# A change to a kernel

A Trainium2 kernel in raw Bass. Each change is traced through the code before it is run; then its result is given, and at the end why.

## The inputs

The reference program's inputs, by name, type and shape:

~~~text
x: float32 [8, 128, 256]
ctx_2048: float32 [8, 128, 256]
L0_attn_Wq: float32 [2048, 256]
L0_attn_Wk: float32 [512, 256]
L0_attn_Wv: float32 [512, 256]
L0_attn_Wo: float32 [256, 2048]
L0_xattn_ssm_kernel: float32 [16, 256]
L0_xattn_D: float32 [16]
L0_ffn_W_gate: float32 [16, 256]
L0_ffn_W_qkv: float32 [768, 256]
~~~

## The kernel

This version passes the check below. Parts that the changes do not touch are left out, as marked.

~~~python
import concourse.bass as bass
from concourse import mybir
from contextlib import ExitStack
FP32 = mybir.dt.float32
BF16 = mybir.dt.bfloat16
FP32R = mybir.dt.float32r
ALU = mybir.AluOpType
ACT = mybir.ActivationFunctionType
AX = mybir.AxisListType
P = 128
NB = 8
D = 256
C = D // P
NG = 4
HG = 4
NH = NG * HG
NS = 2
BH = NB // NS
TOK = BH * P
UNITS = NG * NS
XH = 16
HD = 8
NPAIR = HD * (HD + 1) // 2
PAIR_AT = [sum(HD - e for e in range(d)) for d in range(HD)]
FH = 16
FD = 16
FB = P // FD
FC = 4
CW = FC * FD
YW = 32
GROUP = 32
EPS = 1e-5
CONV = 4
COLS = ["K", "Q0", "Q1", "Q2", "Q3", "V"]
FRONT = ["K", "Q0", "Q1", "Q2", "Q3", "V", "C0"]
BODY = ["K", "Q0", "Q1", "Q2", "Q3", "C1", "C2", "C3", "C0", "V"]
LAST = ["C1", "C2", "C3"]
ROPED = ["K", "Q0", "Q1", "Q2", "Q3"]
def decoder_kernel(nc, xt_d, x_d, wqkv_d, wo_d, toep_d, dcoef_d, ctx_d, wf_d, cos_d, sin_d, ident_d,
                   anti_d, causal_d, ties_d, out_d):
    ctx = ExitStack()
    with ctx:
        def sb(name, shape, dt=FP32):
            return ctx.enter_context(nc.sbuf_tensor(name, shape, dt))
        def sem(name):
            return ctx.enter_context(nc.semaphore(name))
# ... lines 47 to 86 left out
        rstd1 = sb("rstd1", [P, NB])
        stats_of = [sb(f"stats{n}", [P, 6]) for n in (2, 3)]
        mean_var_of = [sb(f"mean_var{n}", [P, 2]) for n in (2, 3)]
        var_eps1 = sb("var_eps1", [P, NB])
        var_eps_of = [sb(f"var_eps{n}", [P, 1]) for n in (2, 3)]
        rstd_of = [sb(f"rstd{n}", [P, 1]) for n in (2, 3)]
# ... lines 93 to 117 left out
        bank = [ctx.enter_context(nc.psum_tensor(f"bank{i}", [P, 512], FP32)) for i in range(8)]
# ... lines 119 to 143 left out
        mask_done = sem("mask_done")
# ... lines 145 to 167 left out
        acc_done = sem("acc_done")
        ln1 = [sem(f"ln1_{n}") for n in ("stats", "aggr", "eps", "rstd", "out")]
        ln2 = [sem(f"ln2_{n}") for n in ("sum", "stats", "aggr", "eps", "rstd", "out")]
        ln3 = [sem(f"ln3_{n}") for n in ("sum", "stats", "aggr", "eps", "rstd", "out")]
        x1T_done = sem("x1T_done")
        qmix_done = sem("qmix_done")
# ... lines 174 to 178 left out
        x2copy_done = sem("x2copy_done")
# ... lines 180 to 207 left out
        def proj_count(u, i):
            return len(FRONT) + len(BODY) * u + i + 1
        def item_bank(i):
            return proj_bank[(len(FRONT) + i) % 2]
        def rope_count(u_next, name):
            return len(ROPED) * u_next + ROPED.index(name) + 1
        def rope_parity(j_next, name):
            return (len(ROPED) * j_next + ROPED.index(name)) % 2
        def two_back(eng, done, n, k):
            if k >= 2:
                eng.wait_ge(done, 4 * n + k - 1)
        def at_least(eng, done, n, back):
            if not (isinstance(n, int) and n < back):
                eng.wait_ge(done, n - back + 1)
        block = ctx.enter_context(nc.Block())
        def phase_a(eng, unit):
            for v in range(NG - 1):
                unit(v, 0, True, True)
                unit(v, 1, True, True)
            unit(NG - 1, 0, True, False)
            unit(NG - 1, 1, False, False)
        def phase_b(seq):
            for b in range(NB):
                seq(b, b % 2)
        NEAR, FAR = range(0, HD // 2), range(HD // 2, HD)
        def pair_products(eng, b, j, distances):
            q = qmix[:, j, :].rearrange("p (a i) -> p a i", i=HD)
            pr = prod[:, j, :, :, :].rearrange("p a j i -> p a (j i)")
            y = y36[:, b, :, :, :].rearrange("p c h n -> p (c h) n")
            for d in distances:
                at, n = PAIR_AT[d], HD - d
                last = eng.tensor_tensor(pr[:, :, d * HD:d * HD + (n - 1) * (HD + 1) + 1:HD + 1],
                                         y[:, :, at:at + n], q[:, :, 0:n], ALU.mult)
                if d:
                    last = eng.tensor_tensor(pr[:, :, d:d + (n - 1) * (HD + 1) + 1:HD + 1],
                                             y[:, :, at:at + n], q[:, :, d:HD], ALU.mult)
            return last
        @block.sync
        def _(sp):
            def load_toep(u, j):
                if not (isinstance(u, int) and u <= 1):
                    sp.wait_ge(proj_done, proj_count(u - 2, BODY.index("C3")))
                sp.dma_start(toep[:, j, :, :], toep_d[:, bass.ds(2 * u, 2), :]).then_inc(in_toep[j], 16)
            sp.dma_start(x_raw[:, :, :], xt_d[:, 0, :, :]).then_inc(in_xt, 16)
            sp.dma_start(cos[:, :], cos_d).then_inc(in_trig, 16)
            sp.dma_start(sin[:, :], sin_d).then_inc(in_trig, 16)
            sp.dma_start(ctxT[:, :, :, :], ctx_d).then_inc(in_ctx, 16)
            load_toep(0, 0)
            sp.dma_start(dcoef[:, :], dcoef_d).then_inc(in_skip, 16)
            sp.dma_start(anti[:, :], anti_d).then_inc(in_skip, 16)
            sp.dma_start(ident[:, :], ident_d).then_inc(in_ident, 16)
            sp.wait_ge(x_lo_done, 1)
            sp.dma_start(x_raw[:, :, :], xt_d[:, 1, :, :]).then_inc(in_xt, 16)
            sp.dma_start(wo_raw[:, :, :], wo_d[:, 0:HG, :]).then_inc(in_wo, 16)
            load_toep(1, 1)
            sp.dma_start(x[:, :, :], x_d).then_inc(in_x, 16)
            for v in range(NG - 1):
                sp.wait_ge(w_lo_done, 2 * v + 2)
                sp.dma_start(w_raw[:, :, :], wqkv_d[:, v + 1, :, :]).then_inc(in_w, 16)
                sp.wait_ge(wo_lo_done, v + 1)
                sp.dma_start(wo_raw[:, :, :], wo_d[:, bass.ds(HG * v + HG, HG), :]).then_inc(in_wo, 16)
                load_toep(2 * v + 2, 0)
                load_toep(2 * v + 3, 1)
            sp.dma_start(wf[:, :, :], wf_d).then_inc(in_ffn, 16)
            sp.dma_start(causal_raw[:, :], causal_d).then_inc(in_ffn, 16)
            sp.dma_start(ties[:, :], ties_d).then_inc(in_ffn, 16)
            for b in range(NB):
                sp.wait_ge(ln3[5], b + 1)
                sp.dma_start(out_d[b, :, :], x[:, b, :]).then_inc(stored, 16)
            sp.wait_ge(stored, 16 * NB)
        @block.tensor
        def _(pe):
# ... lines 280 to 290 left out
            def v_turn(u_next, out):
                pe.wait_ge(vT_done, u_next + 1)
                for b in range(BH):
                    last = pe.transpose(out[:, b * P:(b + 1) * P], vT[:, b * P:(b + 1) * P], ident[:, :])
                last.then_inc(v_turned, 1)
# ... lines 296 to 345 left out
            def unit(v, j, has_next, has_more):
# ... lines 347 to 383 left out
                def output(k):
                    t = 4 * u + k
                    if k == 0:
                        pe.wait_ge(wo_lo_done, v + 1)
                    pe.wait_ge(head_lo_done, t + 1)
                    for h in range(HG):
                        for n, (hp, wp) in enumerate(((head_hi, wo_hi), (head_hi, wo_lo),
                                                      (head_lo, wo_hi))):
                            last = pe.matmul(acc_bank[k // 2][:, (k % 2) * D:(k % 2 + 1) * D],
                                             hp[:, k % 2, h * P:(h + 1) * P], wp[:, 4 * v + h, :],
                                             start=(h + n == 0), stop=(h == HG - 1 and n == 2))
                    last.then_inc(wo_done, 1)
                if not has_next:
# ... lines 397 to 403 left out
                    scores(u, j, 3)
                    pe.wait_ge(conv_done, CONV * UNITS)
                    x1_turn(0, 0)
                    output(0)
# ... lines 408 to 442 left out
                turn(3)
                output(2)
                values(3)
                item("V")
                scores(u + 1, 1 - j, 1)
                v_turn(u + 1, item_bank(BODY.index("V")))
                output(3)
            def x1_turn(b, j):
                pe.wait_ge(ln1[4], b + 1)
                if isinstance(b, int) and b == 1:
                    pe.wait_ge(qmix_done, 1)
                else:
                    at_least(pe, x2copy_done, b, 2)
                for c in range(C):
                    last = pe.transpose(mix_bank[:, c * P:(c + 1) * P], x[:, b, c * P:(c + 1) * P],
                                        ident[:, :])
                last.then_inc(x1T_done, 1)
            def mix_turn(b, j):
                pe.wait_ge(mixT_done, b + 1)
                pe.wait_ge(qmix_done, NB if isinstance(b, int) and b == NB - 1 else b + 2)
                for c in range(C):
                    last = pe.transpose(mix_bank[:, c * P:(c + 1) * P], mixT[:, j, c * P:(c + 1) * P],
                                        ident[:, :])
                last.then_inc(mix_done, 1)
            def x2_turn(b, j):
                pe.wait_ge(ln2[5], b + 1)
                for c in range(C):
                    last = pe.transpose(mix_bank[:, c * P:(c + 1) * P], x[:, b, c * P:(c + 1) * P],
                                        ident[:, :])
                last.then_inc(x2T_done, 1)
            def gate_project(b, j):
                pe.wait_ge(x2copy_done, b + 1)
                at_least(pe, kblock_done, b, 1)
                for c in range(C):
                    last = pe.matmul(tf_bank[:, D:D + FH], x2T[:, j, c * P:(c + 1) * P],
                                     wf[:, c, 3 * D:3 * D + FH], start=(c == 0), stop=(c == C - 1))
                last.then_inc(gate_mm_done, 1)
            def kv_project(b, j, c):
                if c == 0:
                    at_least(pe, masked_done, b, 1)
                    at_least(pe, ynorm_done, b, 3)
                last = pe.matmul(kvf_bank[:, :], x2T[:, j, c * P:(c + 1) * P], wf[:, c, D:3 * D],
                                 start=(c == 0), stop=(c == C - 1))
                if c == C - 1:
                    last.then_inc(kvf_done, 1)
            def query_project(b, j):
                pe.wait_ge(gate_done, b + 1)
                for n in range(C):
                    for c in range(C):
                        last = pe.matmul(tf_bank[:, n * P:(n + 1) * P], wf[:, c, n * P:(n + 1) * P],
                                         x2T[:, j, c * P:(c + 1) * P], start=(c == 0), stop=(c == C - 1))
                last.then_inc(qT_done, 1)
            def key_turn(b):
                pe.wait_ge(krep_done, b + 1)
                pe.wait_ge(qf_done, b + 1)
                for e in range(2):
                    last = pe.transpose(tf_bank[:, e * P:(e + 1) * P], krep[:, e * P:(e + 1) * P], ident[:, :])
                last.then_inc(ksT_done, 1)
            def fscores(b, j, pair):
                if pair == 0:
                    pe.wait_ge(kblock_done, b + 1)
                if 4 * b + 2 * pair > 1:
                    pe.wait_ge(fexp_done, 4 * b + 2 * pair - 1)
                both = (2 * pair, 2 * pair + 1)
                bank_of = [fscore_bank[(4 * b + c) % 3] for c in range(FC)]
                for c in both:
                    pe.matmul(bank_of[c][:, :].rearrange("p (h k) -> p h k", k=P), identb[:, :],
                              causal[:, :].unsqueeze(1).to_broadcast([P, 4, P]), start=True, stop=False)
                for n in range(C):
                    for c in both:
                        rows = slice(c * GROUP, (c + 1) * GROUP)
                        last = pe.matmul(bank_of[c][:, n * D:(n + 1) * D], qf[rows, j, n, :],
                                         kblock[rows, j, :], start=False, stop=(n == C - 1),
                                         tile_position=(c * GROUP, 0))
                        if n == C - 1:
                            last.then_inc(fscores_done, 1)
            def fturn(b, c):
                pe.wait_ge(fexp_done, 4 * b + c + 1)
                at_least(pe, fptcopy_done, 4 * b + c, 1)
                for h in range(4):
                    last = pe.transpose(fprobT_bank[:, h * P:(h + 1) * P],
                                        prob[:, c % 2, h * P:(h + 1) * P], ident[:, :])
                last.then_inc(fpt_done, 1)
            def fvalues(b, c):
                pe.wait_ge(fptcopy_done, 4 * b + c + 1)
                if c == 0:
                    pe.wait_ge(vext_done, b + 1)
                    at_least(pe, yT_copied, b, 1)
                for h in range(4):
                    last = pe.matmul(y_bank[h * YW:(h + 1) * YW, c * P:(c + 1) * P], vext[:, b, :],
                                     probT[:, c % 2, h * P:(h + 1) * P], start=True, stop=True,
                                     tile_position=(0, h * YW))
                if c == FC - 1:
                    last.then_inc(yT_done, 1)
            def y_turn(b):
                pe.wait_ge(yT_copied, b + 1)
                pe.wait_ge(masked_done, min(b + 3, NB))
                at_least(pe, ynorm_done, b, 1)
                for c in range(FC):
                    last = pe.transpose(kvf_bank[:, c * P:(c + 1) * P], yT[:, c * P:(c + 1) * P],
                                        ident[:, :])
                last.then_inc(y_done, 1)
            phase_a(pe, unit)
            pe.wait_ge(acc_done, 2 * UNITS - 1)
            kv_project(0, 0, 0)
            kv_project(0, 0, 1)
            query_project(0, 0)
            mix_turn(1, 1)
            key_turn(0)
            x2_turn(1, 1)
            x1_turn(3, 1)
            gate_project(1, 1)
            pe.wait_ge(mask_done, 1)
            pe.wait_ge(acc_done, 2 * UNITS)
            fscores(0, 0, 0)
            kv_project(1, 1, 0)
            kv_project(1, 1, 1)
            query_project(1, 1)
            mix_turn(2, 0)
            def seq(b, j):
                fturn(b, 0)
                fscores(b, j, 1)
                if b:
                    fvalues(b - 1, 3)
                fturn(b, 1)
                if b + 1 < NB:
                    key_turn(b + 1)
                fvalues(b, 0)
                if b:
                    y_turn(b - 1)
                if b + 2 < NB:
                    x2_turn(b + 2, j)
                if b + 1 < NB:
                    fscores(b + 1, 1 - j, 0)
                fturn(b, 2)
                fvalues(b, 1)
                if b + 4 < NB:
                    x1_turn(b + 4, j)
                if b + 2 < NB:
                    gate_project(b + 2, j)
                    kv_project(b + 2, j, 0)
                fturn(b, 3)
                fvalues(b, 2)
                if b + 2 < NB:
                    kv_project(b + 2, j, 1)
                if b + 3 < NB:
                    mix_turn(b + 3, 1 - j)
                if b + 2 < NB:
                    query_project(b + 2, j)
            phase_b(seq)
            fvalues(NB - 1, 3)
            y_turn(NB - 1)
        @block.scalar
        def _(act):
            act.dma_start(w_raw[:, :, 0:3 * P], wqkv_d[:, 0, :, 0:3 * P]).then_inc(in_w_first, 16)
            act.dma_start(w_raw[:, :, 3 * P:], wqkv_d[:, 0, :, 3 * P:]).then_inc(in_w, 16)
            def split_w(g, part, uses):
                if g == 0 and part == 0:
                    act.wait_ge(in_w_first, 16)
                elif g == 0 or part == 0:
                    act.wait_ge(in_w, 16 * g + 16)
# ... lines 604 to 607 left out
            def split_wo(g):
                act.wait_ge(in_wo, 16 * g + 16)
                act.copy(wo_hi[:, bass.ds(HG * g, HG), :], wo_raw[:, :, :]).then_inc(wo_hi_done, 1)
# ... lines 611 to 622 left out
            def copy_vT(bank_in, count):
                act.wait_ge(proj_done, count)
                act.copy(vT[:, :], bank_in[:, :]).then_inc(vT_done, 1)
            def copy_v(u_next, j_next, bank_in):
                act.wait_ge(v_turned, u_next + 1)
                act.copy(v_tok[:, j_next, :], bank_in[:, :]).then_inc(v_done, 1)
            def conv_copy(j, i, h, bank_in, count):
                act.wait_ge(proj_done, count)
                act.copy(y36[:, :, i % 2, h, :],
                         bank_in[:, 0:NB * NPAIR].rearrange("p (b n) -> p b n", b=NB)
                         ).then_inc(conv_done, 1)
# ... lines 634 to 654 left out
            def unit(v, j, has_next, has_more):
                u = 2 * v + j
                items = BODY if has_next else LAST
                def item(name):
                    if name not in items:
                        return
                    at = items.index(name)
                    if name == "V":
                        copy_vT(item_bank(at), proj_count(u, at))
                    elif name == "C0":
                        conv_copy(1 - j, 0, 4 * v + 2 * j + 2, item_bank(at), proj_count(u, at))
                    elif name[0] == "C":
                        i = int(name[1])
                        conv_copy(j, i, 4 * v + 2 * j + i // 2, item_bank(at), proj_count(u, at))
                    else:
                        rotate(u + 1, j + 1, name, item_bank(at), proj_count(u, at))
                def head_copy(k):
                    t = 4 * u + k
                    act.wait_ge(pv_done, t + 1)
                    two_back(act, wo_done, u, k)
                    act.copy(head_hi[:, k % 2, :], headT_bank[:, :]).then_inc(head_hi_done, 1)
                if not has_next:
                    item("C1")
                    item("C2")
                    item("C3")
                    head_copy(0)
                    exps(u, 2)
                    mix_query(0, 0)
                    exps(u, 3)
                    head_copy(1)
                    mix_query(1, 1)
                    head_copy(2)
                    head_copy(3)
                    return
                item("K")
                item("Q0")
                head_copy(0)
                item("Q1")
                exps(u, 2)
                item("Q2")
                item("Q3")
                head_copy(1)
                item("C1")
                exps(u, 3)
                item("C2")
                if j == 0 and has_more:
                    split_w(v + 1, 0, proj_count(u, BODY.index("Q1")))
                item("C3")
                head_copy(2)
                exps(u + 1, 0)
                item("C0")
                if j == 1:
                    split_wo(v + 1)
                head_copy(3)
                item("V")
                if j == 0 and has_more:
                    split_w(v + 1, 1, proj_count(u, BODY.index("V")))
                copy_v(u + 1, 1 - j, item_bank(BODY.index("V")))
                exps(u + 1, 1)
            def mix_query(b, j):
                act.wait_ge(x1T_done, b + 1)
                at_least(act, prod_done, b, 2)
                act.copy(qmix[:, j, :], mix_bank[:, 0:D]).then_inc(qmix_done, 1)
            def x2_copy(b, j):
                act.wait_ge(x2T_done, b + 1)
                act.copy(x2T[:, j, :], mix_bank[:, 0:D]).then_inc(x2copy_done, 1)
            def gate_copy(b):
                act.wait_ge(gate_mm_done, b + 1)
                at_least(act, chosen_done, b, 1)
                act.mul(gate[:, :], tf_bank[:, D:D + FH], -1.0).then_inc(gate_done, 1)
            def query_copy(b, j):
                act.wait_ge(qT_done, b + 1)
                act.mul(w_raw[:, j, 0:D], tf_bank[:, 0:D], FD ** -0.5).then_inc(qf_done, 1)
            def gate_exp(b):
                act.wait_ge(gneg_done, b + 1)
                at_least(act, gprob_done, b, 1)
                act.activation(gexp[:, :], gate[:, :], ACT.Exp, bias=gneg[:, 0:1], scale=-1.0,
                               accum_out=gsum[:, 0:1]).then_inc(gexp_done, 1)
            def key_copy(b, j):
                act.wait_ge(ksT_done, b + 1)
                act.copy(kblock[:, j, :], tf_bank[:, 0:D]).then_inc(kblock_done, 1)
            def values_in(b):
                act.wait_ge(shared_done, b + 1)
                act.wait_ge(gprob_done, b + 1)
                act.wait_ge(const_set, 1)
                act.activation(vext[:, b, 0:FD], kv_shared[:, 1, :], ACT.Copy,
                               scale=gprob[:, 0:1]).then_inc(vext_done, 1)
            def fexps(b, c):
                act.wait_ge(fmax_done, 4 * b + c + 1)
                at_least(act, fpt_done, 4 * b + c, 2)
                scored = fscore_bank[(4 * b + c) % 3]
                for h in range(4):
                    last = act.activation(prob[:, c % 2, h * P:(h + 1) * P], scored[:, h * P:(h + 1) * P],
                                          ACT.Exp, bias=fneg_max[:, c, h:h + 1])
                last.then_inc(fexp_done, 1)
            def fprob_copy(b, c):
                act.wait_ge(fpt_done, 4 * b + c + 1)
                act.copy(probT[:, c % 2, :], fprobT_bank[:, :]).then_inc(fptcopy_done, 1)
            def yT_copy(b):
                act.wait_ge(yT_done, b + 1)
                at_least(act, y_done, b, 1)
                act.copy(yT, y_bank[:, :]).then_inc(yT_copied, 1)
            phase_a(act, unit)
            x2_copy(0, 0)
            gate_copy(0)
            mix_query(2, 0)
            gate_exp(0)
            query_copy(0, 0)
            key_copy(0, 0)
            x2_copy(1, 1)
            mix_query(3, 1)
            gate_copy(1)
            values_in(0)
            gate_exp(1)
            fexps(0, 0)
            query_copy(1, 1)
            values_in(1)
            def seq(b, j):
                if b:
                    fprob_copy(b - 1, 3)
                fexps(b, 1)
                fprob_copy(b, 0)
                if b + 1 < NB:
                    key_copy(b + 1, 1 - j)
                if b:
                    yT_copy(b - 1)
                fexps(b, 2)
                fprob_copy(b, 1)
                if b + 2 < NB:
                    x2_copy(b + 2, j)
                fexps(b, 3)
                fprob_copy(b, 2)
                if b + 4 < NB:
                    mix_query(b + 4, j)
                if b + 2 < NB:
                    gate_copy(b + 2)
                if b + 1 < NB:
                    fexps(b + 1, 0)
                if b + 2 < NB:
                    gate_exp(b + 2)
                    query_copy(b + 2, j)
                    values_in(b + 2)
            phase_b(seq)
            fprob_copy(NB - 1, 3)
            yT_copy(NB - 1)
        @block.vector
        def _(dve):
            def take_cos(u_next, j_next, name, bank_in):
                r, par = rope_count(u_next, name), rope_parity(j_next, name)
                dve.wait_ge(rot_done, r)
                if not (isinstance(r, int) and r <= 2):
                    dve.wait_ge(rope_done, r - 2)
                dve.tensor_tensor(t_cos[:, par, :].rearrange("p (b t) -> p b t", b=BH),
                                  bank_in[:, :].rearrange("p (b t) -> p b t", b=BH),
                                  cos[:, :].unsqueeze(1).to_broadcast([P, BH, P]),
                                  ALU.mult).then_inc(cos_done, 1)
# ... lines 811 to 824 left out
            def split_lo(lo, raw, hi, hi_ready, count, done):
                dve.wait_ge(hi_ready, count)
                dve.tensor_tensor(lo, raw, hi.bitcast(FP32), ALU.subtract).then_inc(done, 1)
            def split_w(g, part):
                cols = slice(part * 3 * P, (part + 1) * 3 * P)
                split_lo(w_lo[:, :, cols], w_raw[:, :, cols], w_hi[:, :, cols], w_hi_done,
                         2 * g + part + 1, w_lo_done)
# ... lines 832 to 849 left out
            def row_max(u, k):
                t = 4 * u + k
                dve.wait_ge(scores_done, t + 1)
                dve.tensor_reduce(neg_max[:, k % 2, :],
                                  score_bank[k % 2][:, :].rearrange("p (h k) -> p h k", h=HG),
                                  axis=AX.X, op=ALU.max, negate=True).then_inc(max_done, 1)
            def invert(u, k):
                t = 4 * u + k
                dve.wait_ge(exp_done, t + 1)
                dve.reciprocal(rden[:, k % 2, :], den[:, k % 2, :]).then_inc(rden_done, 1)
# ... lines 860 to 866 left out
                def cos_item(name):
                    take_cos(u + 1, j + 1, name, item_bank(BODY.index(name)))
                def add_item(name):
                    add_sin(u + 1, j + 1, name)
                def prob_copy(k):
                    t = 4 * u + k
                    dve.wait_ge(pt_done, t + 1)
                    two_back(dve, pv_done, u, k)
                    dve.tensor_copy(probT[:, k % 2, :], probT_bank[:, :]).then_inc(ptcopy_done, 1)
# ... lines 876 to 956 left out
            def first_stats(s):
                dve.wait_ge(acc_done, 2 * (UNITS - 1 + s))
                for i in range(BH):
                    last = dve.bn_stats(stats[:, i, :], x[:, s * BH + i, :])
                last.then_inc(ln1[0], 1)
                dve.wait_ge(ln1[0], s + 1)
                for i in range(BH):
                    last = dve.bn_aggr(mean_var1[:, s * BH + i, :], stats[:, i, :])
                last.then_inc(ln1[1], 1)
                dve.wait_ge(ln1[1], s + 1)
                dve.tensor_scalar(var_eps1[:, s * BH:(s + 1) * BH], mean_var1[:, s * BH:(s + 1) * BH, 1],
                                  EPS, None, ALU.add).then_inc(ln1[2], 1)
            def first_apply(b, j):
                dve.wait_ge(ln1[3], b // BH + 1 if isinstance(b, int) else NS)
                dve.tensor_scalar(x[:, b, :], x[:, b, :], mean_var1[:, b, 0:1], rstd1[:, bass.ds(b, 1)],
                                  ALU.subtract, ALU.mult).then_inc(ln1[4], 1)
            def norm_stats(n, ln, b, src):
                dve.wait_ge(ln[0], b + 1)
                dve.bn_stats(stats_of[n][:, :], src).then_inc(ln[1], 1)
            def norm_aggr(n, ln, b):
                dve.wait_ge(ln[1], b + 1)
                dve.memset(carrier[:, n:n + 1], 0.0)
                dve.bn_aggr(mean_var_of[n][:, :], stats_of[n][:, :]).then_inc(ln[2], 1)
            def norm_eps(n, ln, b):
                dve.wait_ge(ln[2], b + 1)
                dve.tensor_scalar(var_eps_of[n][:, :], mean_var_of[n][:, 1:2], EPS, None, ALU.add
                                  ).then_inc(ln[3], 1)
            def norm_apply(n, ln, b, src, out):
                dve.wait_ge(ln[4], b + 1)
                dve.tensor_scalar(out, src, mean_var_of[n][:, 0:1], rstd_of[n][:, 0:1],
                                  ALU.subtract, ALU.mult).then_inc(ln[5], 1)
            def second_apply(b, j):
                norm_apply(0, ln2, b, x[:, b, :], x[:, b, :])
            def mix_sum(b, j):
                dve.wait_ge(prod_done, b + 1)
                at_least(dve, mix_done, b, 2)
                dve.tensor_reduce(mixT[:, j, :], prod[:, j, :, :, :], axis=AX.X, op=ALU.add
                                  ).then_inc(mixT_done, 1)
            def add_mix(b, j):
                dve.wait_ge(mix_done, b + 1)
                dve.wait_ge(ln1[4], b + 1)
                dve.tensor_tensor(x[:, b, :], mix_bank[:, 0:D], x[:, b, :], ALU.add).then_inc(ln2[0], 1)
            def mix_norm(b, j):
                add_mix(b, j)
                norm_stats(0, ln2, b, x[:, b, :])
                norm_aggr(0, ln2, b)
                norm_eps(0, ln2, b)
                second_apply(b, j)
            def gating(b):
                dve.wait_ge(gate_done, b + 1)
                at_least(dve, gexp_done, b, 1)
                dve.tensor_reduce(gneg[:, 0:1], gate[:, :], axis=AX.X, op=ALU.min).then_inc(gneg_done, 1)
                dve.wait_ge(gneg_done, b + 1)
                dve.scalar_tensor_tensor(gscore[:, :], gate[:, :], gneg[:, 0:1], ties[:, :],
                                         ALU.is_equal, ALU.mult).then_inc(gscore_done, 1)
                dve.wait_ge(gscore_done, b + 1)
                dve.tensor_reduce(gbest[:, 0:1], gscore[:, :], axis=AX.X, op=ALU.max
                                  ).then_inc(gbest_done, 1)
                dve.wait_ge(gbest_done, b + 1)
                dve.tensor_scalar(chosen[:, :], gscore[:, :], gbest[:, 0:1], None, ALU.is_equal
                                  ).then_inc(chosen_done, 1)
            kz = krep[:, :].rearrange("p (n x) -> p n x", x=P + FD)[:, :, 0:P].rearrange(
                "p n (g x) -> p n g x", x=2 * FD)[:, :, :, 0:FD]
            def share(b):
                dve.wait_ge(chosen_done, b + 1)
                dve.wait_ge(kvf_done, b + 1)
                dve.tensor_tensor(kv_masked[:, :, :, :],
                                  kvf_bank[:, :].rearrange("p (n d h) -> p n d h", n=2, h=FH),
                                  chosen[:, :].unsqueeze(1).unsqueeze(2).to_broadcast([P, 2, FD, FH]),
                                  ALU.mult).then_inc(masked_done, 1)
                dve.wait_ge(gexp_done, b + 1)
                at_least(dve, vext_done, b, 1)
                dve.reciprocal(gprob[:, 0:1], gsum[:, 0:1]).then_inc(gprob_done, 1)
                dve.wait_ge(masked_done, b + 1)
                dve.tensor_reduce(kv_shared[:, :, :], kv_masked[:, :, :, :], axis=AX.X, op=ALU.add).then_inc(shared_done, 1)
                dve.wait_ge(shared_done, b + 1)
                at_least(dve, ksT_done, b, 1)
                dve.tensor_copy(kz, kv_shared[:, 0, :].unsqueeze(1).unsqueeze(1).to_broadcast([P, 2, FC, FD])
                                ).then_inc(krep_done, 1)
            def frow_max(b, c):
                dve.wait_ge(fscores_done, 4 * b + c + 1)
                dve.tensor_reduce(fneg_max[:, c, :],
                                  fscore_bank[(4 * b + c) % 3][:, :].rearrange("p (h k) -> p h k", h=4),
                                  axis=AX.X, op=ALU.max, negate=True).then_inc(fmax_done, 1)
            y = kvf_bank[:, :].rearrange("p (h d) -> p h d", h=FH)
            def y_flat(b):
                return ynorm[b % 2][:, :, :].rearrange("p h d -> p (h d)")
            def y_invert(b):
                dve.wait_ge(y_done, b + 1)
                dve.reciprocal(yden[:, :], y[:, :, FD]).then_inc(yden_done, 1)
            def y_scale(b):
                dve.wait_ge(yden_done, b + 1)
                dve.tensor_tensor(ynorm[b % 2][:, :, :], y[:, :, 0:FD],
                                  yden[:, :].unsqueeze(2).to_broadcast([P, FH, FD]), ALU.mult
                                  ).then_inc(ynorm_done, 1)
            phase_a(dve, unit)
            mix_sum(1, 1)
            add_mix(1, 1)
            norm_stats(0, ln2, 1, x[:, 1, :])
            norm_aggr(0, ln2, 1)
            norm_eps(0, ln2, 1)
            share(0)
            second_apply(1, 1)
            first_apply(3, 1)
            first_stats(1)
            gating(1)
            frow_max(0, 0)
            frow_max(0, 1)
            mix_sum(2, 0)
            share(1)
            mix_norm(2, 0)
            first_apply(4, 0)
            def seq(b, j):
                frow_max(b, 2)
                frow_max(b, 3)
                if b:
                    y_invert(b - 1)
                    y_scale(b - 1)
                if b + 3 < NB:
                    mix_sum(b + 3, 1 - j)
                if b + 2 < NB:
                    gating(b + 2)
                if b + 1 < NB:
                    frow_max(b + 1, 0)
                    frow_max(b + 1, 1)
                if b + 2 < NB:
                    share(b + 2)
                if b:
                    norm_stats(1, ln3, b - 1, y_flat(b - 1))
                if b + 3 < NB:
                    add_mix(b + 3, 1 - j)
                    norm_stats(0, ln2, b + 3, x[:, b + 3, :])
                if b:
                    norm_aggr(1, ln3, b - 1)
                if b + 3 < NB:
                    norm_aggr(0, ln2, b + 3)
                if b:
                    norm_eps(1, ln3, b - 1)
                if b + 3 < NB:
                    norm_eps(0, ln2, b + 3)
                if b + 5 < NB:
                    first_apply(b + 5, 1 - j)
                if b:
                    norm_apply(1, ln3, b - 1, y_flat(b - 1), x[:, b - 1, :])
                if b + 3 < NB:
                    second_apply(b + 3, 1 - j)
            phase_b(seq)
            y_invert(NB - 1)
            y_scale(NB - 1)
            norm_stats(1, ln3, NB - 1, y_flat(NB - 1))
            norm_aggr(1, ln3, NB - 1)
            norm_eps(1, ln3, NB - 1)
            norm_apply(1, ln3, NB - 1, y_flat(NB - 1), x[:, NB - 1, :])
        @block.gpsimd
        def _(pool):
            def pairs(u_next, head, buf, distances=range(HD)):
                if not (isinstance(u_next, int) and u_next <= 1):
                    pool.wait_ge(proj_done, proj_count(u_next - 2, BODY.index("C3")))
                src = ctxT[:, :, bass.ds(head * NB, 2 * NB), :]
                for d in distances:
                    at, n = PAIR_AT[d], HD - d
                    last = pool.tensor_tensor(kv[:, buf, :, :, at:at + n], src[:, :, :, 0:n],
                                              src[:, :, :, d:HD], ALU.mult)
                if distances[-1] == HD - 1:
                    last.then_inc(kv_done, 1)
# ... lines 1122 to 1135 left out
            def split_wo(g):
                pool.wait_ge(wo_hi_done, g + 1)
                heads = bass.ds(HG * g, HG)
                pool.tensor_tensor(wo_lo[:, heads, :], wo_raw[:, :, :], wo_hi[:, heads, :].bitcast(FP32),
                                   ALU.subtract).then_inc(wo_lo_done, 1)
# ... lines 1141 to 1148 left out
            def unit(v, j, has_next, has_more):
                u = 2 * v + j
                def sin_item(name):
                    times_sin(u + 1, j + 1, name)
                if not has_next:
                    pool.wait_ge(const_set, 1)
                    power(rstd1[:, 0:BH], var_eps1[:, 0:BH], ln1, 1)
                    pool.wait_ge(conv_done, CONV * UNITS)
                    normalize(u, 2)
                    pool.wait_ge(qmix_done, 1)
                    products(0, 0, FAR)
                    normalize(u, 3)
                    return
                sin_item("K")
                sin_item("Q0")
                sin_item("Q1")
                normalize(u, 2)
                sin_item("Q2")
                sin_item("Q3")
                pairs(u + 1, 4 * v + 2 * j + 2, 1 - j)
                normalize(u, 3)
                normalize(u + 1, 0)
                if j == 1:
                    split_wo(v + 1)
                normalize(u + 1, 1)
            def second_power(b):
                power(rstd_of[0][:, :], var_eps_of[0][:, :], ln2, b + 1)
            def products(b, j, distances):
                if distances[0] == 0:
                    pool.wait_ge(qmix_done, b + 1)
                    at_least(pool, mixT_done, b, 2)
                last = pair_products(pool, b, j, distances)
                if distances[-1] == HD - 1:
                    last.then_inc(prod_done, 1)
            def add_ffn(b):
                pool.wait_ge(ynorm_done, b + 1)
                pool.wait_ge(ln2[5], b + 1)
                y_flat = ynorm[b % 2][:, :, :].rearrange("p h d -> p (h d)")
                pool.tensor_tensor(y_flat, y_flat, x[:, b, :], ALU.add).then_inc(ln3[0], 1)
            def power(dst, src, ln, count):
                pool.wait_ge(ln[-3], count)
                pool.tensor_tensor(dst, src, half_pow[:, 0:dst.shape[1]], ALU.pow).then_inc(ln[-2], 1)
            phase_a(pool, unit)
            products(1, 1, NEAR)
            second_power(0)
            products(1, 1, FAR)
            products(2, 0, NEAR)
            second_power(1)
            products(2, 0, FAR)
            products(3, 1, NEAR)
            power(rstd1[:, BH:NB], var_eps1[:, BH:NB], ln1, 2)
            products(3, 1, FAR)
            second_power(2)
            def seq(b, j):
                if b:
                    add_ffn(b - 1)
                if b + 4 < NB:
                    products(b + 4, j, NEAR)
                    products(b + 4, j, FAR)
                if b:
                    power(rstd_of[1][:, :], var_eps_of[1][:, :], ln3, b)
                if b + 3 < NB:
                    second_power(b + 3)
            phase_b(seq)
            add_ffn(NB - 1)
            power(rstd_of[1][:, :], var_eps_of[1][:, :], ln3, NB)
def _layouts(a):
    import numpy as np
    f = np.float32
    x = np.asarray(a["x"]).reshape(NB * P, D)
    L = {}
    L["xt"] = x.T.reshape(C, P, NS, TOK).transpose(1, 2, 0, 3)
    L["x"] = x.reshape(NB, P, D).transpose(1, 0, 2)
    wq = np.asarray(a["L0_attn_Wq"]).reshape(NG, HG * P, D)
    wk = np.asarray(a["L0_attn_Wk"]).reshape(NG, P, D)
    wv = np.asarray(a["L0_attn_Wv"]).reshape(NG, P, D)
    w = np.concatenate([wk, wq, wv], axis=1)
    L["wqkv"] = w.transpose(0, 2, 1).reshape(NG, C, P, 6 * P).transpose(2, 0, 1, 3)
    L["wo"] = np.asarray(a["L0_attn_Wo"]).T.reshape(NH, P, D).transpose(1, 0, 2)
    filt = np.asarray(a["L0_xattn_ssm_kernel"])
    padded = np.concatenate([np.zeros((XH, P - 1), f), filt], axis=1)
    L["toep"] = np.stack([padded[:, p:p + D] for p in range(P)])
    L["dcoef"] = np.broadcast_to(np.asarray(a["L0_xattn_D"])[None, :], (P, XH))
    c = np.asarray(a["ctx_2048"]).reshape(NB, XH, HD, C, P)[..., ::-1]
    L["ctx"] = c.transpose(4, 3, 1, 0, 2).reshape(P, C, XH * NB, HD)
    qkv = np.asarray(a["L0_ffn_W_qkv"])
    shared = qkv[D:].reshape(2, FH, FD, D).transpose(0, 2, 1, 3).reshape(2 * D, D)
    query = qkv[:D].reshape(FC, 2, 2, FD, D).transpose(1, 0, 2, 3, 4).reshape(D, D)
    wf = np.concatenate([query, shared, np.asarray(a["L0_ffn_W_gate"])], axis=0)
    L["wf"] = wf.T.reshape(C, P, 3 * D + FH).transpose(1, 0, 2)
    inv = (f(1.0) / f(10000.0) ** (np.arange(0, P, 2, dtype=f) / f(P))).astype(f)
    angle = np.repeat(np.arange(P, dtype=f)[:, None] * inv[None, :], 2, axis=1).T
    root = float(P) ** -0.25
    sign = np.where(np.arange(P) < P // 2, -1.0, 1.0)[:, None]
    L["cos"] = (np.cos(angle).astype(np.float64) * root).astype(f)
    L["sin"] = (np.sin(angle).astype(np.float64) * root * sign).astype(f)
    L["ident"] = np.eye(P, dtype=f)
    L["anti"] = np.eye(P, dtype=f)[::-1]
    L["causal"] = np.where(np.tril(np.ones((P, P))) > 0, 0.0, -1e30).astype(f)
    L["ties"] = np.broadcast_to(np.arange(FH, 0, -1).astype(f)[None, :], (P, FH))
    return {k: np.ascontiguousarray(v) for k, v in L.items()}
def kernel(**inputs):
# ... lines 1251 to 1254 left out
    for name, a in _layouts(inputs).items():
        arrays[f"in_{name}"] = a
        args.append(nc.dram_tensor(f"in_{name}", a.shape, mybir.dt.from_np(a.dtype),
                                   kind="ExternalInput").ap())
    out = nc.dram_tensor("out", (NB, P, D), FP32, kind="ExternalOutput").ap()
# ... lines 1260 to 1263 left out
~~~

## The check

Each version is built for the chip and then run in the instruction-level simulator with its race detector on. The run must end, and the outputs must be finite and agree with the reference within bounds. A version can fail by a data race, a semaphore race, a deadlock, NaN or inf, wrong values, a read of memory that it has not written, or a refusal by the build. The simulator fills memory that was never written with NaN and refuses most reads of bytes that still belong to an earlier tile.

## Change 1, to the kernel above

~~~diff
--- before.py
+++ after.py
@@ -226,9 +226,6 @@
                 unit(v, 1, True, True)
             unit(NG - 1, 0, True, False)
             unit(NG - 1, 1, False, False)
-        def phase_b(seq):
-            for b in range(NB):
-                seq(b, b % 2)
         NEAR, FAR = range(0, HD // 2), range(HD // 2, HD)
         def pair_products(eng, b, j, distances):
             q = qmix[:, j, :].rearrange("p (a i) -> p a i", i=HD)
@@ -449,17 +446,17 @@
                 output(3)
             def x1_turn(b, j):
                 pe.wait_ge(ln1[4], b + 1)
-                if isinstance(b, int) and b == 1:
-                    pe.wait_ge(qmix_done, 1)
-                else:
-                    at_least(pe, x2copy_done, b, 2)
+                if b in (1, 3):
+                    pe.wait_ge(qmix_done, b)
+                elif b:
+                    pe.wait_ge(x2copy_done, max(1, b - 2))
                 for c in range(C):
                     last = pe.transpose(mix_bank[:, c * P:(c + 1) * P], x[:, b, c * P:(c + 1) * P],
                                         ident[:, :])
                 last.then_inc(x1T_done, 1)
             def mix_turn(b, j):
                 pe.wait_ge(mixT_done, b + 1)
-                pe.wait_ge(qmix_done, NB if isinstance(b, int) and b == NB - 1 else b + 2)
+                pe.wait_ge(qmix_done, min(b + 3, NB) if b else 2)
                 for c in range(C):
                     last = pe.transpose(mix_bank[:, c * P:(c + 1) * P], mixT[:, j, c * P:(c + 1) * P],
                                         ident[:, :])
@@ -544,54 +541,48 @@
                 last.then_inc(y_done, 1)
             phase_a(pe, unit)
             pe.wait_ge(acc_done, 2 * UNITS - 1)
-            kv_project(0, 0, 0)
-            kv_project(0, 0, 1)
-            query_project(0, 0)
-            mix_turn(1, 1)
-            key_turn(0)
-            x2_turn(1, 1)
-            x1_turn(3, 1)
-            gate_project(1, 1)
-            pe.wait_ge(mask_done, 1)
-            pe.wait_ge(acc_done, 2 * UNITS)
-            fscores(0, 0, 0)
-            kv_project(1, 1, 0)
-            kv_project(1, 1, 1)
-            query_project(1, 1)
-            mix_turn(2, 0)
-            def seq(b, j):
-                fturn(b, 0)
-                fscores(b, j, 1)
-                if b:
-                    fvalues(b - 1, 3)
-                fturn(b, 1)
-                if b + 1 < NB:
-                    key_turn(b + 1)
-                fvalues(b, 0)
-                if b:
-                    y_turn(b - 1)
-                if b + 2 < NB:
-                    x2_turn(b + 2, j)
-                if b + 1 < NB:
-                    fscores(b + 1, 1 - j, 0)
-                fturn(b, 2)
-                fvalues(b, 1)
-                if b + 4 < NB:
-                    x1_turn(b + 4, j)
-                if b + 2 < NB:
-                    gate_project(b + 2, j)
-                    kv_project(b + 2, j, 0)
-                fturn(b, 3)
-                fvalues(b, 2)
-                if b + 2 < NB:
-                    kv_project(b + 2, j, 1)
-                if b + 3 < NB:
-                    mix_turn(b + 3, 1 - j)
-                if b + 2 < NB:
-                    query_project(b + 2, j)
-            phase_b(seq)
-            fvalues(NB - 1, 3)
-            y_turn(NB - 1)
+            pe.wait_ge(acc_done, 2 * UNITS - 1)
+            def seq(i):
+                if 0 <= i < NB:
+                    fturn(i, 0)
+                if 0 <= i + 1 < NB:
+                    kv_project(i + 1, (i + 1) % 2, 1)
+                    query_project(i + 1, (i + 1) % 2)
+                if 0 <= i - 1 < NB:
+                    fvalues(i - 1, 3)
+                if 1 <= i + 2 < NB:
+                    mix_turn(i + 2, i % 2)
+                if 0 <= i < NB:
+                    fturn(i, 1)
+                if 0 <= i + 1 < NB:
+                    key_turn(i + 1)
+                if 0 <= i < NB:
+                    fvalues(i, 0)
+                if 0 <= i - 1 < NB:
+                    y_turn(i - 1)
+                if 0 <= i + 1 < NB:
+                    fscores(i + 1, (i + 1) % 2, 0)
+                if 1 <= i + 2 < NB:
+                    x2_turn(i + 2, i % 2)
+                if 0 <= i < NB:
+                    fturn(i, 2)
+                    fvalues(i, 1)
+                if 1 <= i + 2 < NB:
+                    gate_project(i + 2, i % 2)
+                if 3 <= i + 5 < NB:
+                    x1_turn(i + 5, (i + 1) % 2)
+                if 0 <= i + 2 < NB:
+                    kv_project(i + 2, i % 2, 0)
+                if 0 <= i < NB:
+                    fturn(i, 3)
+                    fvalues(i, 2)
+                if 0 <= i + 1 < NB:
+                    fscores(i + 1, (i + 1) % 2, 1)
+            for i in range(-2, NB + 2):
+                if i == -1:
+                    pe.wait_ge(mask_done, 1)
+                    pe.wait_ge(acc_done, 2 * UNITS)
+                seq(i)
         @block.scalar
         def _(act):
             act.dma_start(w_raw[:, :, 0:3 * P], wqkv_d[:, 0, :, 0:3 * P]).then_inc(in_w_first, 16)
@@ -755,48 +746,38 @@
                 at_least(act, y_done, b, 1)
                 act.copy(yT, y_bank[:, :]).then_inc(yT_copied, 1)
             phase_a(act, unit)
-            x2_copy(0, 0)
-            gate_copy(0)
-            mix_query(2, 0)
-            gate_exp(0)
-            query_copy(0, 0)
-            key_copy(0, 0)
-            x2_copy(1, 1)
-            mix_query(3, 1)
-            gate_copy(1)
-            values_in(0)
-            gate_exp(1)
-            fexps(0, 0)
-            query_copy(1, 1)
-            values_in(1)
-            def seq(b, j):
-                if b:
-                    fprob_copy(b - 1, 3)
-                fexps(b, 1)
-                fprob_copy(b, 0)
-                if b + 1 < NB:
-                    key_copy(b + 1, 1 - j)
-                if b:
-                    yT_copy(b - 1)
-                fexps(b, 2)
-                fprob_copy(b, 1)
-                if b + 2 < NB:
-                    x2_copy(b + 2, j)
-                fexps(b, 3)
-                fprob_copy(b, 2)
-                if b + 4 < NB:
-                    mix_query(b + 4, j)
-                if b + 2 < NB:
-                    gate_copy(b + 2)
-                if b + 1 < NB:
-                    fexps(b + 1, 0)
-                if b + 2 < NB:
-                    gate_exp(b + 2)
-                    query_copy(b + 2, j)
-                    values_in(b + 2)
-            phase_b(seq)
-            fprob_copy(NB - 1, 3)
-            yT_copy(NB - 1)
+            def seq(i):
+                if 0 <= i + 1 < NB:
+                    x2_copy(i + 1, (i + 1) % 2)
+                if 0 <= i - 1 < NB:
+                    fprob_copy(i - 1, 2)
+                if 0 <= i < NB:
+                    fexps(i, 0)
+                if 2 <= i + 4 < NB:
+                    mix_query(i + 4, i % 2)
+                if 0 <= i + 1 < NB:
+                    gate_copy(i + 1)
+                if 0 <= i - 1 < NB:
+                    fprob_copy(i - 1, 3)
+                if 0 <= i < NB:
+                    fexps(i, 1)
+                if 0 <= i + 1 < NB:
+                    gate_exp(i + 1)
+                if 0 <= i < NB:
+                    fprob_copy(i, 0)
+                    fexps(i, 2)
+                if 0 <= i + 1 < NB:
+                    query_copy(i + 1, (i + 1) % 2)
+                if 0 <= i - 1 < NB:
+                    yT_copy(i - 1)
+                if 0 <= i + 1 < NB:
+                    values_in(i + 1)
+                    key_copy(i + 1, (i + 1) % 2)
+                if 0 <= i < NB:
+                    fprob_copy(i, 1)
+                    fexps(i, 3)
+            for i in range(-2, NB + 2):
+                seq(i)
         @block.vector
         def _(dve):
             def take_cos(u_next, j_next, name, bank_in):
@@ -1050,63 +1031,42 @@
                                   yden[:, :].unsqueeze(2).to_broadcast([P, FH, FD]), ALU.mult
                                   ).then_inc(ynorm_done, 1)
             phase_a(dve, unit)
-            mix_sum(1, 1)
-            add_mix(1, 1)
-            norm_stats(0, ln2, 1, x[:, 1, :])
-            norm_aggr(0, ln2, 1)
-            norm_eps(0, ln2, 1)
-            share(0)
-            second_apply(1, 1)
-            first_apply(3, 1)
-            first_stats(1)
-            gating(1)
-            frow_max(0, 0)
-            frow_max(0, 1)
-            mix_sum(2, 0)
-            share(1)
-            mix_norm(2, 0)
-            first_apply(4, 0)
-            def seq(b, j):
-                frow_max(b, 2)
-                frow_max(b, 3)
-                if b:
-                    y_invert(b - 1)
-                    y_scale(b - 1)
-                if b + 3 < NB:
-                    mix_sum(b + 3, 1 - j)
-                if b + 2 < NB:
-                    gating(b + 2)
-                if b + 1 < NB:
-                    frow_max(b + 1, 0)
-                    frow_max(b + 1, 1)
-                if b + 2 < NB:
-                    share(b + 2)
-                if b:
-                    norm_stats(1, ln3, b - 1, y_flat(b - 1))
-                if b + 3 < NB:
-                    add_mix(b + 3, 1 - j)
-                    norm_stats(0, ln2, b + 3, x[:, b + 3, :])
-                if b:
-                    norm_aggr(1, ln3, b - 1)
-                if b + 3 < NB:
-                    norm_aggr(0, ln2, b + 3)
-                if b:
-                    norm_eps(1, ln3, b - 1)
-                if b + 3 < NB:
-                    norm_eps(0, ln2, b + 3)
-                if b + 5 < NB:
-                    first_apply(b + 5, 1 - j)
-                if b:
-                    norm_apply(1, ln3, b - 1, y_flat(b - 1), x[:, b - 1, :])
-                if b + 3 < NB:
-                    second_apply(b + 3, 1 - j)
-            phase_b(seq)
-            y_invert(NB - 1)
-            y_scale(NB - 1)
-            norm_stats(1, ln3, NB - 1, y_flat(NB - 1))
-            norm_aggr(1, ln3, NB - 1)
-            norm_eps(1, ln3, NB - 1)
-            norm_apply(1, ln3, NB - 1, y_flat(NB - 1), x[:, NB - 1, :])
+            def seq(i):
+                if 0 <= i - 2 < NB:
+                    y_invert(i - 2)
+                    y_scale(i - 2)
+                if 1 <= i + 1 < NB:
+                    second_apply(i + 1, (i + 1) % 2)
+                if 0 <= i - 3 < NB:
+                    norm_apply(1, ln3, i - 3, y_flat(i - 3), x[:, i - 3, :])
+                if 0 <= i < NB:
+                    frow_max(i, 0)
+                    frow_max(i, 1)
+                if 1 <= i + 2 < NB:
+                    mix_sum(i + 2, i % 2)
+                if 1 <= i + 1 < NB:
+                    gating(i + 1)
+                if 0 <= i < NB:
+                    frow_max(i, 2)
+                if 0 <= i - 2 < NB:
+                    norm_stats(1, ln3, i - 2, y_flat(i - 2))
+                    norm_aggr(1, ln3, i - 2)
+                    norm_eps(1, ln3, i - 2)
+                if 0 <= i + 1 < NB:
+                    share(i + 1)
+                if 1 <= i + 2 < NB:
+                    add_mix(i + 2, i % 2)
+                    norm_stats(0, ln2, i + 2, x[:, i + 2, :])
+                    norm_aggr(0, ln2, i + 2)
+                    norm_eps(0, ln2, i + 2)
+                if 0 <= i < NB:
+                    frow_max(i, 3)
+                if i == -1:
+                    first_stats(1)
+                if 3 <= i + 5 < NB:
+                    first_apply(i + 5, (i + 1) % 2)
+            for i in range(-2, NB + 3):
+                seq(i)
         @block.gpsimd
         def _(pool):
             def pairs(u_next, head, buf, distances=range(HD)):
@@ -1192,26 +1152,20 @@
             products(1, 1, NEAR)
             second_power(0)
             products(1, 1, FAR)
-            products(2, 0, NEAR)
-            second_power(1)
-            products(2, 0, FAR)
-            products(3, 1, NEAR)
-            power(rstd1[:, BH:NB], var_eps1[:, BH:NB], ln1, 2)
-            products(3, 1, FAR)
-            second_power(2)
-            def seq(b, j):
-                if b:
-                    add_ffn(b - 1)
-                if b + 4 < NB:
-                    products(b + 4, j, NEAR)
-                    products(b + 4, j, FAR)
-                if b:
-                    power(rstd_of[1][:, :], var_eps_of[1][:, :], ln3, b)
-                if b + 3 < NB:
-                    second_power(b + 3)
-            phase_b(seq)
-            add_ffn(NB - 1)
-            power(rstd_of[1][:, :], var_eps_of[1][:, :], ln3, NB)
+            def seq(i):
+                if i == -1:
+                    power(rstd1[:, BH:NB], var_eps1[:, BH:NB], ln1, 2)
+                if 0 <= i < NB:
+                    add_ffn(i)
+                if 2 <= i + 5 < NB:
+                    products(i + 5, (i + 1) % 2, NEAR)
+                    products(i + 5, (i + 1) % 2, FAR)
+                if 0 <= i < NB:
+                    power(rstd_of[1][:, :], var_eps_of[1][:, :], ln3, i + 1)
+                if 1 <= i + 4 < NB:
+                    second_power(i + 4)
+            for i in range(-3, NB + 1):
+                seq(i)
 def _layouts(a):
     import numpy as np
     f = np.float32
~~~

### Trace

1. The diff, hunk by hunk.
   - `phase_b` is removed. Each engine gets its own `seq(i)` over a shifted range.
   - PE `x1_turn`: for b in (1, 3) it waits `qmix_done` >= b, otherwise for b > 0 `x2copy_done` >= max(1, b-2). It writes `mix_bank`.
   - PE `mix_turn`: waits `qmix_done` >= min(b+3, NB), or 2 for b = 0. It writes `mix_bank`.
   - PE phase B: `seq(i)` for i = -2..9, with `acc_done` >= 2 * UNITS - 1 waited twice, and `mask_done` and `acc_done` >= 2 * UNITS waited at i = -1. It touches `tf_bank`, `kvf_bank`, `mix_bank`, `fscore_bank`, `y_bank`.
   - ACT phase B: `seq(i)` for i = -2..9, reordering `x2_copy`, `mix_query`, `gate_copy`, `gate_exp`, `query_copy`, `key_copy`, `values_in`, `fexps`.
   - DVE phase B: `seq(i)` for i = -2..10, touching `x`, `mixT`, `stats`, `rstd1`, `ln1`, `ln2`, `ln3`.
   - Pool phase B: `seq(i)` for i = -3..8, with `power(rstd1[:, BH:NB], ..., ln1, 2)` at i = -1.
   - No tile, shape or operand is new, so no space sum is needed.

2. The duplicate wait. `pe.wait_ge(acc_done, 2 * UNITS - 1)` stands twice. The count is monotone, so the second passes at once. Harmless.

3. PE first trips.
   - i = -2: `x1_turn(3, 1)` (i+5 = 3), then `kv_project(0, 0, 0)`. `mix_turn`, `x2_turn` and `gate_project` need i+2 >= 1 and are skipped.
   - i = -1: `kv_project(0,0,1)`, `query_project(0,0)`, `mix_turn(1,1)`, `key_turn(0)`, `fscores(0,0,0)`, `x2_turn(1,1)`, `gate_project(1,1)`, `x1_turn(4,0)`, `kv_project(1,1,0)`, `fscores(0,0,1)`.
   - Middle trip i = 3: `mix_turn(5)` needs `qmix_done` >= 8, after `x1_turn(7)` was issued at i = 2. Consistent.
   - Last real trips: `fvalues(7, 3)` and `y_turn(7)` at i = 8, nothing at i = 9. Every block is covered.

   `x1_turn(3)` waits `qmix_done` >= 3, which means ACT has drained block 2's transpose from `mix_bank`. That protects the bank, provided ACT can reach `mix_query(2)`.

4. ACT first trips.
   - i = -2: `x2_copy` needs i+1 >= 0, that is -1 >= 0, so it is skipped. `if 2 <= i + 4 < NB: mix_query(i + 4, i % 2)` gives `mix_query(2, 0)`. Nothing else runs.
   - i = -1: `x2_copy(0, 0)`, `mix_query(3, 1)`, `gate_copy(0)`, `gate_exp(0)`, `query_copy(0, 0)`, `values_in(0)`, `key_copy(0, 0)`.

   The removed order was `x2_copy(0, 0)`, `gate_copy(0)`, `mix_query(2, 0)`. So `mix_query(2)` has moved ahead of `x2_copy(0)`. Does `mix_query(2)` depend on that copy?

5. Following it.
   - `mix_query(2)` runs `act.wait_ge(x1T_done, 3)`. The increments come from `last.then_inc(x1T_done, 1)` in `x1_turn`, one per block.
   - Blocks 0 and 1 give 2. ACT's last phase A unit, printed whole, consumes exactly these two by `mix_query(0, 0)` and `mix_query(1, 1)`.
   - The third must come from `x1_turn(2)`. Its call lies in the partly left out PE `unit`, since neither the old nor the new phase B list calls it. `x1_turn(3)` cannot stand in for it, because it needs `qmix_done` >= 3, which `mix_query(2)` itself would produce.
   - For b = 2 the new body takes `elif b: pe.wait_ge(x2copy_done, max(1, b - 2))`, so `x2copy_done` >= 1. The old line `at_least(pe, x2copy_done, b, 2)` asked for 2-2+1 = 1 as well, so the wait is unchanged.
   - `x2copy_done` rises only in `x2_copy`. ACT's printed phase A unit has no `x2_copy`, so the first is `x2_copy(0)` at i = -1, behind `mix_query(2)`.

   The cycle: ACT `mix_query(2)` waits for PE `x1_turn(2)`, which waits for ACT `x2_copy(0)`, which stands behind `mix_query(2)` in ACT's own stream. Semaphore waits on one stream are taken in order; the Trainium skill's "PSUM — Partial Sum Buffer" calls the ScalarE queue strict FIFO. Could the hidden placement of `x1_turn(2)` open it? No: anywhere in PE's stream it carries the same wait, and without the call `x1T_done` would never reach 3. The cycle is closed on every schedule.

6. Pool and DVE, for a second fault.
   - Pool after the fixed part: i = -3 gives `products(2, 0, ...)` and `second_power(1)`. i = -2 gives `products(3, 1, ...)` and `second_power(2)`. i = -1 gives `power(rstd1[:, BH:NB], ..., ln1, 2)`, `products(4, 0, ...)`, `second_power(3)`.
   - DVE: i = -2 gives `first_apply(3, 1)`, waiting `ln1[3]` >= 3//4+1 = 1, supplied by Pool's last phase A unit.
   - DVE i = -1 gives `mix_sum(1)`, `share(0)`, `add_mix(1)`, the norm chain for 1, `first_stats(1)`, `first_apply(4, 0)`. The last waits `ln1[3]` >= 4//4+1 = 2.
   - DVE i = 0 gives `second_apply(1)`, the row maxima, `mix_sum(2)`, `gating(1)`, `share(1)`, `add_mix(2)`, `norm_eps(2)`.

   `second_power(2)` calls `power(..., ln2, 3)`, which waits `ln[-3]`. `ln2` has six entries, so this is the eps semaphore, index 3, at 3. The third increment is `norm_eps(2)` on DVE at i = 0. That stands behind `first_apply(4)`, which needs the second `ln1[3]` increment. Only Pool's `power` at i = -1 gives it, and that stands behind `second_power(2)`.

   The old list issued that `power` between `products(3, 1, NEAR)` and `products(3, 1, FAR)`, ahead of `second_power(2)`. This is a second closed cycle, independent of the first and also free of timing.

7. Remaining places, briefly.
   - `gating(0)` is skipped in the new DVE list (1 <= i+1), as the old phase B list also began with `gating(1)`; block 0's belongs to the unseen part.
   - `y_invert` and `y_scale` reach block 7 at i = 9, and `norm_apply` reaches block 7 at i = 10, inside `range(-2, NB + 3)`.
   - `add_ffn(7)` and its `power` run at Pool i = 8, inside `range(-3, NB + 1)`. Tails are complete.
   - `y_turn` keeps `masked_done` >= min(b+3, NB). For b = 0 it is reached at PE i = 1 and needs `share(2)`, which DVE issues at i = 1. That needs `kv_project(2, ..., 1)`, issued on PE earlier in i = 1, so this link is satisfiable.
   - Could a race surface before the stall? `x1_turn(3)` on `mix_bank` is held by `qmix_done` >= 3, never met, so the new phase B bank traffic on PE does not start.

8. Weighing. Two cycles are certain. The first met is ACT's `mix_query(2)` ahead of `x2_copy(0)`, at the first instruction of ACT's phase B; the Pool/DVE cycle through `second_power(2)` and `first_apply(4)` would hold even without it. No operand or space change suggests a build refusal, and no unordered access shows ahead of the stall. The forecast is that the engines wait on each other for ever.

Verdict before the run: it deadlocks (chance of passing: 2 in 100).

### Result

The version deadlocked.

~~~text
DeadlockException: Deadlock detected!
simulate(): machine quiescent with 20 timeline(s) still parked — deadlock:
  Core 0: ACT waits for PE, PE waits for ACT.
  Core 0: ACT is stuck at I-2792 (EventSemaphore, just before kernel.py:708): x1T_done (Sem160) is 2 and must be >= 3. PE I-1473 (Matmult, kernel.py:454) would add 1, but comes 4 instructions after I-1468, where PE is stuck; 5 more instructions would add to it.
  Core 0:
~~~

## Trying a fix

Step 5's cycle: `x1T_done` is 2, `mix_query(2)` needs 3, and five later adds fit blocks 3 to 7. Step 6's cycle needs the `rstd1` power earlier. `gate_copy(0)` behind `mix_query(3)` likely closes a third, through `gating(0)` and `first_apply(3)`. The message is cut.

~~~diff
--- before.py
+++ after.py
@@ -747,6 +747,8 @@
                 act.copy(yT, y_bank[:, :]).then_inc(yT_copied, 1)
             phase_a(act, unit)
+            x2_copy(0, 0)
+            gate_copy(0)
             def seq(i):
-                if 0 <= i + 1 < NB:
+                if 1 <= i + 1 < NB:
                     x2_copy(i + 1, (i + 1) % 2)
                 if 0 <= i - 1 < NB:
@@ -756,5 +758,5 @@
                 if 2 <= i + 4 < NB:
                     mix_query(i + 4, i % 2)
-                if 0 <= i + 1 < NB:
+                if 1 <= i + 1 < NB:
                     gate_copy(i + 1)
                 if 0 <= i - 1 < NB:
@@ -1154,5 +1156,5 @@
             products(1, 1, FAR)
             def seq(i):
-                if i == -1:
+                if i == -2:
                     power(rstd1[:, BH:NB], var_eps1[:, BH:NB], ln1, 2)
                 if 0 <= i < NB:
~~~

ACT again begins phase B with `x2_copy(0)` and `gate_copy(0)`, each issued once, so `x1_turn(2)` and `gating(0)` are served before `mix_query(2)`. Pool's second `rstd1` power now waits only on `first_stats(1)`, which needs neither `products(3)` nor `second_power(2)`. Followed through the later trips, bank reuse and waits close without a cycle. What remains is a hidden alias or ordering in the left-out lines; a pass is likely. Chance of passing: 85 in 100.

The patched version passed the check.

The run confirms that the three edits together end the hang; the patched version was not run on a chip. No hunk was tested alone. The call of `gating(0)` is left out, but wherever it stands in DVE's phase A, `gate_copy(0)` has to come ahead of `mix_query(3, 1)`, as the hoist places it. The patch cures the fault, but Pool's `products(3)` now stands behind the `rstd1` power, and block 0's two copies leave the shifted loop. The duplicate `acc_done` wait remains redundant.

## Why change 1 failed

The deciding rule comes from the code: a wait must not stand ahead, in its own stream, of the increment that its supplier needs. Before the change, ACT's straight list held this order with `x2_copy(0, 0)` and `gate_copy(0)` ahead of `mix_query(2, 0)`, and Pool's list with the `rstd1` power ahead of `second_power(2)`. A chip would hang too: the cycle does not depend on timing, and the Trainium skill's "Debugging Trainium Hangs" names unsatisfiable semaphore waits as a cause.

The trace in hindsight. The forecast was right, by the right cause; step 5 decided it.

Step 7 has one false trip number: "`add_ffn(7)` and its `power` run at Pool i = 8". Under `if 0 <= i < NB:` both run at i = 7, and i = 8 issues nothing. Coverage is still complete.

Step 5 placed `x1_turn(2)` in left-out PE lines by inference; the increment named in the message and the count of later ones bear that out.

The second cycle, in step 6, holds in the code but was not run on its own. The patched version lacks it, since Pool issues the `rstd1` power at i = -2, ahead of `products(3, 1, NEAR)` and `second_power(2)`.

Step 4 lists `mix_query(3, 1)` ahead of `gate_copy(0)`, but the trace does not follow that order. It closes a third cycle, which step 8 does not count. `mix_query(3, 1)` waits for `x1_turn(3, 1)`, which waits for `first_apply(3, 1)`. That call is in DVE's phase B, behind `gating(0)`, which waits for `gate_copy(0)`. The call of `gating(0)` is left out, but `share(0)` needs it and no phase B list holds it, so it belongs to DVE's phase A.

To carry over. When a hand-written prologue is folded into a shifted loop with range guards, list each engine's first trips and check that no wait now stands ahead of the increment, on the same engine, that its supplier needs.
